# A change to a kernel

A Trainium2 kernel in raw Bass. Each change is traced through the code before it is run; then its result is given, and at the end why.

## The inputs

The reference program's inputs, by name, type and shape:

~~~text
x: float32 [16, 128, 256]
ctx_768: float32 [16, 128, 192]
mask_BxS_bk0: bool [16, 128]
g_xattn: float32 [1]
g_ffn: float32 [1]
L0_xattn_Wq: float32 [256, 256]
L0_xattn_Wkv: float32 [512, 192]
L0_ffn_w_router: float32 [256, 8]
L0_ffn_fc1_w: float32 [8, 256, 512]
L0_ffn_fc2_w: float32 [8, 256, 256]
L0_ffn_gate_w: float32 [256, 512]
L0_ffn_up_w: float32 [256, 512]
L0_ffn_down_w: float32 [512, 256]
~~~

## The kernel

This version passes the check below. Parts that the changes do not touch are left out, as marked.

~~~python
from contextlib import ExitStack
import numpy as np
import concourse.bass as bass
from concourse import mybir
ALU = mybir.AluOpType
ACT = mybir.ActivationFunctionType
F32 = mybir.dt.float32
F32R = mybir.dt.float32r
BF16 = mybir.dt.bfloat16
I32 = mybir.dt.int32
U32 = mybir.dt.uint32
U8 = mybir.dt.uint8
# ... lines 13 to 22 left out
CLAMPED = "the tables are clamped to this range on the chip"
# ... lines 24 to 36 left out
def build_program(nc, x, ctx_t, mask, gates, wq, wk, wv, w_router, fc1, fc2, gate_w, up_w, down_w, out):
    T, D = x.shape
    B = T // P
    G = B // 2
    TG = 2 * P
    HK = P // 2
    E = w_router.shape[2]
    FI = fc1.shape[2] // 2
    ISH = gate_w.shape[2]
    R = T + P
    NULL_ROW = E * R
    NT = (2 * T + E * (P - 1)) // P
# ... lines 49 to 51 left out
    NCH = B // CH
    NJ = ISH // P
    xs = nc.dram_tensor("dispatched", (NULL_ROW + P, ROW), F32, kind="Internal").ap()
    ys = nc.dram_tensor("expert_rows", (2 * T, D), F32, kind="Internal").ap()
    x_view = x.rearrange("(b p) d -> p b d", p=P)
    out_view = out.rearrange("(b p) d -> p b d", p=P)
    y_view = ys.rearrange("(p b k) d -> p b k d", p=P, k=2)
    with ExitStack() as es:
        start = {}
        def sb(name, shape, dt=F32):
            start[name] = (nc.sbuf_base + 31) // 32 * 32
            return es.enter_context(nc.sbuf_tensor(name, shape, dt))
        def over(name, place, shape, words=0):
            return nc.alloc_sbuf_tensor_at(name, shape, F32R, offset=start[place] + 4 * words)
# ... lines 66 to 77 left out
        fc1_s = sb("fc1_s", [P, 2 * E, 2 * FI])
        fc2_s = sb("fc2_s", [P, 2 * E, D])
        gate_s = sb("gate_s", [P, 2, ISH])
        up_s = sb("up_s", [P, 2, ISH])
        down_s = sb("down_s", [P, NJ, D])
        x_all = sb("x_all", [P, B, D])
        xt_all = sb("xt_all", [P, 2, T])
        ctx_s = sb("ctx_s", [P, 2, 2, TG])
        work = sb("work", [P, 14 * D + 32])
        xn = work[:, 0:2 * D].rearrange("p (j d) -> p j d", j=2)
        xn_t = work[:, 2 * D:4 * D].rearrange("p (k t) -> p k t", k=2)
        q_rest, k_rest = work[:, 4 * D:6 * D], work[:, 6 * D:8 * D]
        q_pc = work[:, 8 * D:11 * D].bitcast(BF16).rearrange("p (s t) -> p s t", s=3)
        k_pc = work[:, 11 * D:14 * D].bitcast(BF16).rearrange("p (s t) -> p s t", s=3)
        stacks = sb("stacks", [P, 2, 2, HEADS, TG], BF16)
        q_st, k_st = stacks[:, 0], stacks[:, 1]
        v_s = sb("v_s", [P, 2, 2, VW * HEADS])
        probs = sb("probs", [P, 4, 8, P])
        hid_0 = sb("hid_0", [P, NJ, CH * P])
        sig_0 = sb("sig_0", [P, 2, CH * P])
        pc_1 = hid_0[:, :, :].rearrange("p j t -> p (j t)").bitcast(BF16)
        q_pc1 = pc_1[:, 0:6 * D].rearrange("p (s t) -> p s t", s=3)
        k_pc1 = pc_1[:, 6 * D:12 * D].rearrange("p (s t) -> p s t", s=3)
        q_rest1, k_rest1 = sig_0[:, 0, :], sig_0[:, 1, :]
        def q_homes(g):
# ... lines 103 to 109 stand in the diff
            return g - 1 if g >= 3 else 0
        ident = sb("ident", [P, P])
        ident_b = sb("ident_b", [P, P], BF16)
        before = sb("before", [P, P], BF16)
        ones_b = sb("ones_b", [P, P], BF16)
        ones_r = sb("ones_r", [1, P])
        mask_u = sb("mask_u", [P, B // 4], U32)
        mask_f = sb("mask_f", [P, B])
        gate_r = sb("gate_r", [1, 2])
        tg = sb("tg", [P, 2])
        mhalf = sb("mhalf", [P, B])
        st1 = sb("st1", [P, B, 6])
        mv1 = sb("mv1", [P, B, 2])
        ve1 = sb("ve1", [P, B])
        rs1 = sb("rs1", [P, B])
        rm1 = sb("rm1", [P, B])
        nm1 = sb("nm1", [P, B])
# ... lines 127 to 180 left out
        fc1_hi, fc1_lo = over("fc1_hi", "stacks", [P, 2 * E, 2 * FI]), over("fc1_lo", "fc1_s", [P, 2 * E, 2 * FI])
        fc2_hi, fc2_lo = over("fc2_hi", "probs", [P, 2 * E, D]), over("fc2_lo", "fc2_s", [P, 2 * E, D])
        gate_hi, gate_lo = over("gate_hi", "work", [P, 2, ISH]), over("gate_lo", "gate_s", [P, 2, ISH])
        up_hi, up_lo = over("up_hi", "work", [P, 2, ISH], 2 * ISH), over("up_lo", "up_s", [P, 2, ISH])
        down_hi, down_lo = over("down_hi", "work", [P, NJ, D], 4 * ISH), over("down_lo", "down_s", [P, NJ, D])
# ... lines 186 to 218 left out
        y_out = v_s[:, :, :, :].rearrange("p a b c -> p (a b c)")[:, 0:4 * D].rearrange("p (r c) -> p r c", r=4)
        dst_u = slot_u[:, 0, :]
        ps = es.enter_context(nc.psum_tensor("ps", [P, 8, 512], F32))
        ps_s = ps[:, 0:2, :].rearrange("p b (h t) -> p (b h) t", h=4)
        ps_t = ps[:, 2:4, :].rearrange("p b (h t) -> p (b h) t", h=4)
        ps_o = ps[:, 4, :]
        ps_kq = ps[:, 5, :]
        ps_q = [ps[:, 2, :], ps[:, 3, :]]
        ps_n1 = ps[:, 4, :]
        ps_v = ps[:, 6, :]
        ps_c = ps[:, 7, :]
        ps_x = ps_c.rearrange("p (k t) -> p k t", k=2)
# ... lines 231 to 237 stand in the diff
            s_done00 s_done01 s_done10 s_done11 max_ok00 max_ok01 max_ok10 max_ok11 pieces_ok0 pieces_ok1
            maxt_done0 maxt_done1 maxt_ok0 maxt_ok1 rows_in0 rows_in1
            st_done00 st_done01 st_done10 st_done11 probs_ok00 probs_ok01 probs_ok10 probs_ok11
            pv_done00 pv_done01 pv_done10 pv_done11 ot_ok0 ot_ok1 ot_done0 ot_done1 o_read0 o_read1
            ln2_var0 ln2_var1 rs2_ok0 rs2_ok1 xn2_ok0 xn2_ok1 dup_ok0 dup_ok1
            x2t_done xt_ok router_done lg_read dif_ok ex_ok oh_ok w_ok pos_done pos_read slots_ok cum_ok
            scat0 scat1 scat_first table_ok words_ok pads_ok pad_out dve_link pool_link
            g0_done u0_done sig_read hid0_ok gu_done sil_ok hid_ok down_done base_ok
            tile_in0 tile_in1 tile_in2 tile_in3 xst_done xst_ok h_done silm_ok act_ok actt_done actt_ok y_done y_ok
            dst_ok ysc0 ysc1 ysc2 ysc3 y_in0 y_in1 y_in2 y_in3 y_half y_added sig_ok out_done
            fhi_ok flo_ok high_ok low_ok xlo_ok prod_ok hhi_ok f2hi_ok f2lo_ok ahi_ok""".split()
        S = {n: sem(n) for n in names}
        def four(name):
# ... lines 251 to 259 stand in the diff
        k_done, q_done, v_done, v_ok = S["k_done"], S["q_done"], S["v_done"], S["v_ok"]
        k_ok, q_ok = [S["k1_ok"], S["k2_ok"], S["k3_ok"]], [S["q1_ok"], S["q2_ok"], S["q3_ok"]]
        kr_ok, qr_ok, nm_ok = S["kr_ok"], S["qr_ok"], S["nm_ok"]
        g0_done, u0_done, sig_taken, hid0_ok = S["g0_done"], S["u0_done"], S["sig_read"], S["hid0_ok"]
        ctx_in, qst, kst, rows_in, scat = two("ctx_in"), two("qst"), two("kst"), two("rows_in"), two("scat")
        khi = two("khi")
        s_done, max_ok, st_done, probs_ok, pv_done = (four("s_done"), four("max_ok"), four("st_done"),
                                                      four("probs_ok"), four("pv_done"))
        pieces_ok, maxt_done, maxt_ok = two("pieces_ok"), two("maxt_done"), two("maxt_ok")
        ot_ok, ot_done, o_read, ln2_var = two("ot_ok"), two("ot_done"), two("o_read"), two("ln2_var")
        rs2_ok, xn2_ok, dup_ok = two("rs2_ok"), two("xn2_ok"), two("dup_ok")
        x2t_done, xt_ok, router_done, lg_read = S["x2t_done"], S["xt_ok"], S["router_done"], S["lg_read"]
        dif_ok, ex_ok, oh_ok, w_ok = S["dif_ok"], S["ex_ok"], S["oh_ok"], S["w_ok"]
        pos_done, pos_read, slots_ok, cum_ok = S["pos_done"], S["pos_read"], S["slots_ok"], S["cum_ok"]
        scat_first = S["scat_first"]
        table_ok, words_ok, pad_out = S["table_ok"], S["words_ok"], S["pad_out"]
        pads_ok = S["pads_ok"]
        dve_link, pool_link = S["dve_link"], S["pool_link"]
        gu_done, sil_ok, hid_ok, down_done, base_ok = (S["gu_done"], S["sil_ok"], S["hid_ok"], S["down_done"],
                                                       S["base_ok"])
        tile_in = [S[f"tile_in{r}"] for r in range(4)]
        ysc = [S[f"ysc{r}"] for r in range(4)]
        y_got, y_half = [S[f"y_in{c}"] for c in range(4)], S["y_half"]
        xst_done, xst_ok, h_done, silm_ok, act_ok = (S["xst_done"], S["xst_ok"], S["h_done"], S["silm_ok"],
                                                     S["act_ok"])
        actt_done, actt_ok, y_done, y_ok, dst_ok = (S["actt_done"], S["actt_ok"], S["y_done"], S["y_ok"],
                                                    S["dst_ok"])
        fhi_ok, flo_ok, high_ok, low_ok = S["fhi_ok"], S["flo_ok"], S["high_ok"], S["low_ok"]
        f2hi_ok, f2lo_ok, ahi_ok = S["f2hi_ok"], S["f2lo_ok"], S["ahi_ok"]
        xlo_ok, prod_ok, hhi_ok = S["xlo_ok"], S["prod_ok"], S["hhi_ok"]
        y_added, sig_ok, out_done = S["y_added"], S["sig_ok"], S["out_done"]
# ... lines 291 to 294 left out
        def live(g):
            return 0 <= g < G
# ... lines 297 to 314 left out
        def _(sp):
            sp.dma_start(x_all[:, 0:2, :], x_view[:, 0:2, :]).then_inc(x_in0, 16)
            def load_ctx(g):
                if g >= 3:
                    sp.wait_ge(k_done, g - 1)
                    sp.wait_ge(v_done, g - 1)
                sp.dma_start(ctx_home(g), ctx_t[:, :, TG * g:TG * g + TG]).then_inc(ctx_in[g % 2], 16)
# ... lines 322 to 324 left out
                        for h in range(2):
                            sp.wait_ge(st_done[j][h], g - 1)
            def stack_k(g, piece):
                sp.wait_ge(k_ok[piece], g + 1)
                for p, row in K_ROWS:
                    if p == piece and not (p == 0 and (g or row == K_ROWS[2][1])):
                        sp.dma_start(k_st[row:PIECES * HD:PIECES, g % 2].rearrange("p h t -> p (h t)"),
                                     k_homes(g)[0][:, p, :]).then_inc(kst[g % 2], 16)
            def stack_q(g, piece):
                sp.wait_ge(q_ok[piece], g + 1)
                for p, row in Q_ROWS:
# ... lines 336 to 341 stand in the diff
                    sp.wait_ge(st_done[j][0], g - 1)
                    sp.wait_ge(st_done[j][1], g - 1)
                sp.dma_start(q_st[PIECES * HD:PIECES * HD + 3, g % 2, :, P * j:P * j + P],
                             mx_t[:, j, :]).then_inc(rows_in[j], 16)
            load_ctx(0)
            sp.dma_start(mask_u[:, :], mask).then_inc(small_in, 16)
            sp.dma_start(gate_r[:, :], gates).then_inc(small_in, 16)
            sp.dma_start(wv_s[:, :, :], wv).then_inc(wv_in, 16)
            sp.dma_start(x_all[:, 2:4, :], x_view[:, 2:4, :]).then_inc(x_in1, 16)
            load_ctx(1)
# ... lines 352 to 358 stand in the diff
            stack_q(0, 1)
            stack_q(0, 2)
            stack_k(1, 1)
            stack_k(1, 2)
# ... lines 363 to 371 stand in the diff
            for s in range(4, G + 3):
                if live(s - 3):
                    max_rows(s - 3, 0)
                if live(s - 2):
                    stack_q(s - 2, 0)
                    stack_q(s - 2, 1)
                    stack_q(s - 2, 2)
                if live(s - 3):
# ... lines 380 to 385 stand in the diff
                    stack_k(s - 1, 1)
                    stack_k(s - 1, 2)
            sp.wait_ge(zero_row_ok, 1)
            sp.wait_ge(pads_ok, 1)
            pads = nc.values_load_multi_w_load_instructions(
                pad_i[0:1, :], engines=[mybir.EngineType.SP], min_val=0, max_val=NULL_ROW - P)[1]
            for e in range(E):
                sp.dma_start(xs[bass.ds(pads[e], P), :], zrow[:, :]).then_inc(pad_out, 16)
            sp.wait_ge(table_ok, 1)
            first = nc.values_load_multi_w_load_instructions(
                base_i[0:1, 0:HEAD], engines=[mybir.EngineType.SP], min_val=0, max_val=NULL_ROW,
# ... lines 397 to 400 left out
            sp.wait_ge(pad_out, 16 * E)
# ... lines 402 to 417 left out
            for c in range(NCH - 1):
                sp.wait_ge(y_added, c + 1)
                sp.wait_ge(base_ok, CH * (c + 1))
                sp.dma_start(out_view[:, CH * c:CH * c + CH, :], x_all[:, CH * c:CH * c + CH, :]).then_inc(out_done, 16)
            for t in range(0, CH, 2):
                sp.wait_ge(base_ok, B - CH + t + 1)
                sp.dma_start(out_view[:, B - CH + t, :], x_all[:, B - CH + t, :]).then_inc(out_done, 16)
            sp.wait_ge(out_done, 16 * (NCH - 1 + CH))
        @block.gpsimd
        def _(pool):
# ... lines 428 to 446 left out
            nc.gpsimd.iota(dest_i[:, :], pattern=[[-4, 2], [-2, 2], [-1, 2]], base=2 * T,
                           channel_multiplier=-2 * B).then_inc(const_ok, 1)
# ... lines 449 to 451 left out
            def power1(b0, b1, count):
                pool.wait_ge(ln1_var, count)
                nc.gpsimd.tensor_tensor(rs1[:, b0:b1], ve1[:, b0:b1], mhalf[:, b0:b1], ALU.pow).then_inc(rs1_ok, 1)
# ... lines 455 to 486 left out
                    if p == 0 and (g or row == K_ROWS[2][1]):
                        nc.gpsimd.dma_start(k_st[row:PIECES * HD:PIECES, g % 2].rearrange("p h t -> p (h t)"),
                                            k_homes(g)[0][:, p, :]).then_inc(khi[g % 2], 16)
            power1(0, 2, 1)
            power1(2, 4, 2)
            pool.wait_ge(rs1_ok, 2)
            stack_k_high(0)
            third(0, kst, k_ok[1], k_homes(0), k_ok[2])
            third(0, qst, q_ok[1], q_homes(0), q_ok[2])
            power1(4, 6, 3)
            third(1, kst, k_ok[1], k_homes(1), k_ok[2])
# ... lines 498 to 507 stand in the diff
                if live(s - 6):
                    dispatch(s - 6)
                if live(s - 3):
                    power2(s - 3, 1)
                if live(s):
                    third(s, kst, k_ok[1], k_homes(s), k_ok[2])
                    stack_k_high(s)
                    third(s, qst, q_ok[1], q_homes(s), q_ok[2])
            dispatch(G - 4)
            dispatch(G - 3)
            dispatch(G - 2)
# ... lines 519 to 521 left out
            def scatter(t):
# ... lines 523 to 530 left out
                if isinstance(t.i, int) and t.c in (1, 3):
                    c = 2 + t.c // 2
                    tokens = slice(CH * P * c, CH * P * (c + 1))
                    pool.wait_ge(high_ok, c + 2)
                    low_half(xt_lo[:, :, tokens], xt_all[:, :, tokens], xt_hi[:, 2 * c - 4:2 * c - 2, :])
            for n, (low, w, high) in enumerate(((gate_lo, gate_s, gate_hi), (up_lo, up_s, up_hi),
                                                (down_lo, down_s, down_hi))):
                pool.wait_ge(gu_done, NJ)
                pool.wait_ge(f2lo_ok, E)
                if n == 2:
                    pool.wait_ge(down_done, 2 * CH)
                pool.wait_ge(high_ok, n + 1)
                low_half(low[:, :, :], w[:, :, :], high[:, :, :])
            expert_steps(pool, scatter)
        @block.scalar
# ... lines 546 to 556 stand in the diff
                    b = 2 * g + j
                    nc.scalar.activation(xn[:, j, :], x_all[:, b, :], ACT.Identity, bias=nm1[:, b:b + 1],
                                         scale=rm1[:, b:b + 1]).then_inc(xn_ok, 1)
            def first(g, done, taken, homes, ready, whole=ps_kq):
                sa.wait_ge(done, g + 1)
                if g >= 2:
                    last = home_before(g)
                    sa.wait_ge(taken[last % 2], copied(taken, last))
                    if taken is kst:
                        sa.wait_ge(khi[last % 2], high_copied(last))
                nc.scalar.activation(homes[0][:, 0, :], whole, ACT.Copy).then_inc(ready, 1)
            def second(g, rest_ok, homes, ready):
                sa.wait_ge(rest_ok, g + 1)
                nc.scalar.activation(homes[0][:, 1, :], homes[1], ACT.Copy).then_inc(ready, 1)
            def normed_t(g):
# ... lines 572 to 578 stand in the diff
                if g == 0:
                    sa.wait_ge(v_ones_ok, 1)
                    sa.wait_ge(tanh_ok, 1)
                if g >= 2:
                    sa.wait_ge(pv_done[0][1], g - 1)
                    sa.wait_ge(pv_done[1][1], g - 1)
                dst = v_s[:, g % 2].rearrange("p j (h e) -> p j h e", e=VW)[:, :, :, 0:HD]
                nc.scalar.activation(dst, ps_v.rearrange("p (j h e) -> p j h e", j=2, h=HEADS), ACT.Copy,
                                     scale=tg[:, 0:1]).then_inc(v_ok, 1)
            def max_t(g, j):
                sa.wait_ge(maxt_done[j], g + 1)
                if g:
                    sa.wait_ge(rows_in[j], 16 * g)
                nc.scalar.activation(mx_t[:, j, :], ps_m, ACT.Copy).then_inc(maxt_ok[j], 1)
            def exp(g, j, h):
                sa.wait_ge(st_done[j][h], g + 1)
                if g:
                    sa.wait_ge(pv_done[j][h], g)
                nc.scalar.activation(probs[:, 2 * j + h], ps_t, ACT.Exp, scale=HD ** -0.5
                                     ).then_inc(probs_ok[j][h], 1)
            def heads_out(g, j):
# ... lines 600 to 602 left out
                elif g:
# ... lines 604 to 609 left out
            def tokens_t(g):
                sa.wait_ge(x2t_done, g + 1)
                nc.scalar.activation(xt_all[:, :, TG * g:TG * g + TG], ps_x, ACT.Copy).then_inc(xt_ok, 1)
# ... lines 613 to 618 left out
            def high_of_fc1(e):
                sa.wait_ge(fc1_in, 16 * E)
                nc.scalar.activation(fc1_hi[:, 2 * e:2 * e + 2, :], fc1_s[:, 2 * e:2 * e + 2, :],
# ... lines 622 to 630 left out
            nc.scalar.activation(k_f[PIECES * HD:PIECES * HD + 3, :],
                                 ones_b[PIECES * HD:PIECES * HD + 3, 0:1].broadcast_to([3, k_f.shape[1]]),
                                 ACT.Copy, scale=TWO_ONES).then_inc(kones_ok, 1)
            sa.wait_ge(gates_done, 1)
            nc.scalar.activation(tg[:, :], ps_c[:, 0:2], ACT.Tanh).then_inc(tanh_ok, 1)
            norm1(0)
            normed_t(0)
            norm1(1)
            first(0, k_done, kst, k_homes(0), k_ok[0])
            second(0, kr_ok, k_homes(0), k_ok[1])
            first(0, q_done, qst, q_homes(0), q_ok[0], ps_q[0])
            normed_t(1)
            second(0, qr_ok, q_homes(0), q_ok[1])
            sa.wait_ge(q_ok[0], 1)
            for p, row in Q_ROWS:
                if p == 0:
                    sa.dma_start(q_st[row:PIECES * HD:PIECES, 0].rearrange("p h t -> p (h t)"),
                                 q_pc[:, p, :]).then_inc(qst[0], 16)
            first(1, k_done, kst, k_homes(1), k_ok[0])
            values_in(0)
            first(1, q_done, qst, q_homes(1), q_ok[0], ps_q[1])
            second(1, kr_ok, k_homes(1), k_ok[1])
            norm1(2)
# ... lines 654 to 660 stand in the diff
            first(2, q_done, qst, q_homes(2), q_ok[0])
            exp(0, 0, 0)
            max_t(0, 1)
            exp(0, 0, 1)
            second(2, qr_ok, q_homes(2), q_ok[1])
# ... lines 666 to 672 stand in the diff
                if live(s - 5):
                    tokens_t(s - 5)
                if live(s - 2) and s > 4:
                    first(s - 2, q_done, qst, q_homes(s - 2), q_ok[0])
                if live(s - 3):
                    max_t(s - 3, 0)
                if live(s - 2):
                    values_in(s - 2)
                if live(s - 2) and s > 4:
                    second(s - 2, qr_ok, q_homes(s - 2), q_ok[1])
                if live(s - 5):
                    second_row(s - 5, 0)
                if live(s - 4):
# ... lines 686 to 692 stand in the diff
                    max_t(s - 3, 1)
                if live(s - 1):
# ... lines 695 to 700 stand in the diff
                    heads_out(s - 3, 0)
                    exp(s - 3, 1, 0)
                if live(s - 1):
                    second(s - 1, kr_ok, k_homes(s - 1), k_ok[1])
# ... lines 705 to 717 stand in the diff
                                     ACT.Copy).then_inc(f2hi_ok, 1)
            def gate_silu(c, j, bank):
                sa.wait_ge(gu_done, (c - 1) * NJ + j + 1)
                if c == 1 and j < 2:
                    sa.wait_ge(scat[1], ALL_1)
                else:
                    sa.wait_ge(hid_ok, (c - 1) * NJ + j - 1)
                nc.scalar.activation(sil_sh[:, j % 2], ps[:, bank, :], ACT.Silu).then_inc(sil_ok, 1)
            def high_half(out, w):
                nc.scalar.activation(out, w, ACT.Copy).then_inc(high_ok, 1)
            g = G - 1
            exp(g - 1, 1, 1)
# ... lines 730 to 735 left out
            exp(g, 0, 0)
            second_row(g - 2, 1)
            exp(g, 0, 1)
# ... lines 739 to 741 left out
            exp(g, 1, 0)
            tokens_t(g - 1)
            exp(g, 1, 1)
# ... lines 745 to 760 left out
            for e in range(6, E):
                high_of_fc1(e)
            for e in range(E):
# ... lines 764 to 768 left out
            high_half(gate_hi[:, :, :], gate_s[:, :, :])
            gate_silu(1, 2, BANKS_1[0][0])
            high_half(up_hi[:, :, :], up_s[:, :, :])
            gate_silu(1, 3, BANKS_1[1][0])
            high_half(down_hi[:, :, :], down_s[:, :, :])
# ... lines 774 to 818 left out
            for t in range(1, CH, 2):
                sa.wait_ge(base_ok, B - CH + t + 1)
                sa.dma_start(out_view[:, B - CH + t, :], x_all[:, B - CH + t, :]).then_inc(out_done, 16)
        @block.vector
        def _(ve):
# ... lines 824 to 836 left out
            def sums_of(b0, b1):
                for b in range(b0, b1):
                    nc.vector.bn_stats(st1[:, b, :], x_all[:, b, :]).then_inc(dve_link, 1)
                links[0] += b1 - b0
            def moments(b0, b1):
                ve.wait_ge(dve_link, links[0])
                for b in range(b0, b1):
                    nc.vector.bn_aggr(mv1[:, b, :], st1[:, b, :]).then_inc(dve_link, 1)
                links[0] += b1 - b0
                ve.wait_ge(dve_link, links[0])
                nc.vector.tensor_scalar(ve1[:, b0:b1], mv1[:, b0:b1, 1], EPS, None, ALU.add).then_inc(ln1_var, 1)
            def first_norm(b0, b1, count):
                ve.wait_ge(rs1_ok, count)
                link(nc.vector.tensor_tensor(rm1[:, b0:b1], rs1[:, b0:b1], mask_f[:, b0:b1], ALU.mult))
                nc.vector.scalar_tensor_tensor(nm1[:, b0:b1], mv1[:, b0:b1, 0], -1.0, rm1[:, b0:b1],
                                               ALU.mult, ALU.mult).then_inc(nm_ok, 1)
# ... lines 853 to 890 left out
            def residual(g, j):
                ve.wait_ge(o_read[j], g + 1)
                xb = x_all[:, 2 * g + j, :]
# ... lines 894 to 898 left out
            def norm2(g, j):
                ve.wait_ge(rs2_ok[j], g + 1)
                if g == G - 2:
                    ve.wait_ge(v_done, G)
                    ve.wait_ge(q_ok[2], G)
                elif g == 4:
                    ve.wait_ge(scat_first, 64)
                elif g == 5:
                    ve.wait_ge(scat[0], 64)
                nc.vector.tensor_scalar(rows_of[g][:, 2 * j, 0:D], x_all[:, 2 * g + j, :], mv2[:, g % 2, j, 0:1],
# ... lines 909 to 957 left out
            def weights(g):
# ... lines 959 to 969 left out
                half = 4 * (u == len(units) - 1)
                nc.vector.tensor_copy(rows_in_unit[u][:, :, D], dest_f[:, half:half + 2 * n]).then_inc(w_ok, 1)
# ... lines 972 to 975 left out
            ones = v_s[:, :, :, :].rearrange("p a j (h e) -> p (a j h) e", e=VW)[:, :, HD:HD + 1]
            nc.vector.memset(ones, 1.0).then_inc(v_ones_ok, 1)
            ve.wait_ge(x_in0, 16)
            sums_of(0, 2)
            moments(0, 2)
            ve.wait_ge(small_in, 32)
            link(nc.vector.tensor_copy(mask_f[:, :], mask_u[:, :].bitcast(U8)))
            first_norm(0, 2, 1)
            ve.wait_ge(x_in1, 16)
            sums_of(2, 4)
            moments(2, 4)
# ... lines 987 to 993 stand in the diff
            first_norm(4, 6, 3)
            rest(1, ps_q[1], q_ok[0], q_homes(1), q_ok[2], qr_ok)
            ve.wait_ge(const_ok, 11)
            nc.vector.tensor_copy(e_f[:, :], e_i[:, :]).then_inc(dve_link, 1)
            nc.vector.tensor_copy(t_f[:, :], t_i[:, :]).then_inc(dve_link, 1)
            links[0] += 2
            link(nc.vector.tensor_copy(dest_f[:, :], dest_i[:, :]))
            link(nc.vector.tensor_scalar(er_f[:, :], e_f[:, :], float(R), None, ALU.mult))
            relink()
# ... lines 1003 to 1012 stand in the diff
                    norm2(s - 4, 0)
                    norm2(s - 4, 1)
                if live(s - 5):
                    places(s - 5)
                if s == G + 1:
                    gated_0(0)
                    times_0(0)
                if live(s - 2):
                    maxima(s - 2, 0, 1)
                if live(s - 3):
                    attended(s - 3, 0)
                if live(s - 2):
                    pieces(s - 2, 0)
                if s == 2:
# ... lines 1027 to 1038 stand in the diff
                    weights(s - 5)
                if s == G + 1:
                    gated_0(1)
                if live(s - 2):
                    maxima(s - 2, 1, 1)
                if live(s - 4):
                    logits(s - 4)
# ... lines 1046 to 1058 stand in the diff
                if live(s - 3):
                    attended(s - 3, 1)
# ... lines 1061 to 1067 stand in the diff
                    ve.wait_ge(down_done, c * CH + t + 1 if c >= 1 else (t | 1) + 1)
                    xb = x_all[:, at + t, :] if isinstance(at, int) else x_all[:, bass.ds(at + t, 1), :].rearrange(
                        "p a d -> p (a d)")
                    nc.vector.scalar_tensor_tensor(xb, banks[t], tg[:, 1:2], xb, ALU.mult, ALU.add
                                                   ).then_inc(base_ok, 1)
            def times(c, j):
                ve.wait_ge(sil_ok, j + 1)
                nc.vector.tensor_tensor(hid_1[:, j, :], ps[:, BANKS_1[j % 2][1], :], sil_sh[:, j % 2], ALU.mult
                                        ).then_inc(hid_ok, 1)
            def low_of_fc1(e):
                ve.wait_ge(fhi_ok, e + 1)
                nc.vector.tensor_tensor(fc1_lo[:, 2 * e:2 * e + 2, :], fc1_s[:, 2 * e:2 * e + 2, :],
                                        fc1_hi[:, 2 * e:2 * e + 2, :].bitcast(F32), ALU.subtract).then_inc(flo_ok, 1)
            def low_of_fc2(e):
                ve.wait_ge(f2hi_ok, e + 1)
                nc.vector.tensor_tensor(fc2_lo[:, 2 * e:2 * e + 2, :], fc2_s[:, 2 * e:2 * e + 2, :],
                                        fc2_hi[:, 2 * e:2 * e + 2, :].bitcast(F32), ALU.subtract).then_inc(f2lo_ok, 1)
            def table():
# ... lines 1086 to 1109 left out
                link(nc.vector.tensor_scalar(eid_i[:, 0:NT], eid_f[:, :], float(E - 1), None, ALU.min))
# ... lines 1111 to 1152 left out
            for e in range(3, E):
# ... lines 1154 to 1208 left out
            def add_expert(c, k):
                xc = x_all[:, CH * c:CH * c + CH, :]
# ... lines 1211 to 1242 left out
        def _(pe):
            def keys_main(g):
                if g == 0:
                    pe.wait_ge(wk_in, 16)
                elif g == 1:
                    pe.wait_ge(kr_ok, 1)
                elif g == 2:
                    pe.wait_ge(kr_ok, 2)
                else:
                    pe.wait_ge(qr_ok, g)
                pe.wait_ge(ctx_in[g % 2], 16 * (g // 2 + 1))
                for c in range(2):
                    nc.tensor.matmul(ps_kq[:, TG * c:TG * c + TG], wk_s[:, 0, c, :], ctx_home(g)[:, 0, :],
                                     start=c == 0, stop=False)
            def keys_rest(g, c):
                last = nc.tensor.matmul(ps_kq[:, TG * c:TG * c + TG], wk_s[0:HK, 1, c, :], ctx_home(g)[0:HK, 1, :],
                                        start=False, stop=c == 1)
                if c:
                    last.then_inc(k_done, 1)
# ... lines 1262 to 1269 stand in the diff
                                     start=j == 0, stop=False)
            def values_rest(g, j):
                last = nc.tensor.matmul(ps_v[:, D * j:D * j + D], ctx_home(g)[HK:P, 1, P * j:P * j + P],
                                        wv_s[HK:P, 1, :], start=False, stop=j == 1)
                if j:
                    last.then_inc(v_done, 1)
            def queries(g):
                pe.wait_ge(xnt_ok, g + 1)
                if g == 0:
                    pe.wait_ge(wq_in, 16)
                elif g >= 2:
                    pe.wait_ge(kr_ok, g + 1)
                whole = ps_kq if g >= 2 else ps_q[g]
                for c in range(2):
                    for k in range(2):
                        last = nc.tensor.matmul(whole[:, TG * c:TG * c + TG], wq_s[:, k, c, :], xn_t[:, k, :],
# ... lines 1286 to 1295 stand in the diff
                        last = nc.tensor.matmul(to[:, at:at + P], xn[:, j, P * k:P * k + P], ident[:, :],
                                                is_transpose=True, start=True, stop=True)
                last.then_inc(xnt_done, 1)
            def scores(g, j, h):
                if (j, h) == (0, 0):
                    pe.wait_ge(qst[g % 2], 96 * (g // 2 + 1))
                    pe.wait_ge(kst[g % 2], copied(kst, g))
                    pe.wait_ge(khi[g % 2], high_copied(g))
                    if g:
                        pe.wait_ge(max_ok[1][1], g)
                elif h:
# ... lines 1307 to 1309 left out
                for n in range(8):
                    at = (slice(0, PIECES * HD), g % 2, 8 * h + n, slice(P * j, P * j + P))
                    last = nc.tensor.matmul(ps_s[:, n, :], q_st[at], k_st[at], start=True, stop=True)
                last.then_inc(s_done[j][h], 1)
            def max_t(g, j):
# ... lines 1315 to 1319 left out
                elif g == 0:
# ... lines 1321 to 1327 left out
            def scores_t(g, j, h):
                if h == 0:
# ... lines 1330 to 1332 left out
                    elif g:
                        pe.wait_ge(probs_ok[1][1], g)
                    else:
                        pe.wait_ge(kones_ok, 1)
# ... lines 1337 to 1339 left out
                for n in range(8):
                    at = (slice(0, PIECES * HD + 3), g % 2, 8 * h + n, slice(P * j, P * j + P))
                    last = nc.tensor.matmul(ps_t[:, n, :], k_st[at], q_st[at], start=True, stop=True)
                last.then_inc(st_done[j][h], 1)
            def values(g, j, h):
                pe.wait_ge(probs_ok[j][h], g + 1)
                if h == 0:
                    if j:
                        pe.wait_ge(o_read[0], g + 1)
                    else:
                        pe.wait_ge(v_ok, g + 1)
# ... lines 1351 to 1378 left out
            def router(g):
                if g == 0:
                    pe.wait_ge(wr_in, 16)
                pe.wait_ge(xt_ok, g + 1)
                pe.wait_ge(maxt_ok[0], min(g + 3, G))
                for j in range(2):
                    for k in range(2):
                        last = nc.tensor.matmul(ps_c[:, NV * j:NV * j + NV],
                                                xt_all[:, k, TG * g + P * j:TG * g + P * j + P], wr_s[:, k, :],
# ... lines 1388 to 1397 left out
                    at = ps_c[:, 192 + 8 * j:200 + 8 * j]
                    nc.tensor.matmul(at, before[:, :], cnt[:, j, :], start=True, stop=False)
                    for i in range(j):
                        nc.tensor.matmul(at, ones_b[:, :], cnt[:, i, :], start=False, stop=False)
                    last = nc.tensor.matmul(at, ones_b[:, :], cum[:, :], start=False, stop=True)
                if g == G - 1:
                    at = ps_c[:, 224:232]
                    nc.tensor.matmul(at, ones_b[:, :], cum[:, :], start=True, stop=False)
                    for j in range(n):
                        last = nc.tensor.matmul(at, ones_b[:, :], cnt[:, j, :], start=False, stop=j == n - 1)
                last.then_inc(pos_done, 1)
# ... lines 1409 to 1415 stand in the diff
                elif n % 4 == 0:
                    pe.wait_ge(sig_taken, j)
                elif n % 4 == 2 and j:
                    pe.wait_ge(hid0_ok, j)
                last = nc.tensor.matmul(ps[:, BANKS_0[up], :], (gate_s, up_s)[up][:, k, P * j:P * j + P],
                                        xt_all[:, k, 0:CH * P], start=k == 0, stop=k == 1)
                if k:
                    last.then_inc((g0_done, u0_done)[up], 1)
            def shared_1(n):
                j, up, k = n // 4, n // 2 % 2, n % 2
                if n == 0:
                    pe.wait_ge(xt_ok, 4)
                    pe.wait_ge(probs_ok[1][1], G)
                elif n == 4:
                    pe.wait_ge(max_ok[1][1], G)
                elif n % 4 == 0:
                    pe.wait_ge(hid_ok, j - 1)
                last = nc.tensor.matmul(ps[:, BANKS_1[j % 2][up], :], (gate_s, up_s)[up][:, k, P * j:P * j + P],
                                        xt_all[:, k, CH * P:2 * CH * P], start=k == 0, stop=k == 1)
                if n % 4 == 3:
# ... lines 1436 to 1441 stand in the diff
                                            start=i == 0, stop=i == NJ - 1)
                last.then_inc(down_done, 1)
            pe.wait_ge(cum_ok, 1)
            def warm(count):
                for n in range(count):
                    nc.tensor.matmul(ps[:, 0, 0:P], ones_b[:, :], ones_b[:, :], start=True, stop=True)
            warm(56)
            pe.wait_ge(small_in, 32)
            pe.wait_ge(const_ok, 11)
            nc.tensor.matmul(ps_c[:, 0:2], ones_r[:, :], gate_r[:, :], start=True, stop=True).then_inc(gates_done, 1)
            warm(24)
# ... lines 1453 to 1618 left out
            for i in range(NJ):
# ... lines 1620 to 1623 left out
                for t in range(CH):
                    last = nc.tensor.matmul(sums[t], hid_1[:, i, P * t:P * t + P], down_s[:, i, :],
# ... lines 1626 to 1632 left out
            def gate_up(c, j):
# ... lines 1634 to 1636 left out
                for high, low, bank in ((gate_hi, gate_lo, b), (up_hi, up_lo, 2 + b)):
                    for k in range(2):
                        cols = slice(P * j, P * j + P)
# ... lines 1640 to 1642 left out
            def down(c, j):
# ... lines 1644 to 1647 left out
                for t in range(CH):
                    rows = slice(P * t, P * t + P)
# ... lines 1650 to 1653 left out
            pe.wait_ge(fc1_in, 16 * E)
            pe.wait_ge(fc2_in, 16 * E)
            pe.wait_ge(flo_ok, E)
# ... lines 1657 to 1675 left out
            def expert_y(t, d, e):
                par = (t.c + d) % 2
                if t.c + d == 0:
                    pe.wait_ge(f2lo_ok, E)
# ... lines 1680 to 1714 left out
def kernel(x, ctx_768, mask_BxS_bk0, g_xattn, g_ffn, L0_xattn_Wq, L0_xattn_Wkv, L0_ffn_w_router,
# ... lines 1716 to 1719 left out
    def tiles(w, p):
        w = np.asarray(w)
        w = w.reshape(*w.shape[:-2], w.shape[-2] // p, p, w.shape[-1])
# ... lines 1723 to 1727 left out
    batch, seq, d = x.shape
    cy = ctx_768.shape[2]
    w_q, w_kv = np.asarray(L0_xattn_Wq), np.asarray(L0_xattn_Wkv)
    fc1, fc2 = tiles(L0_ffn_fc1_w, 128), tiles(L0_ffn_fc2_w, 128)
    arrays = {
# ... lines 1733 to 1740 left out
        "fc1": fc1.reshape(128, -1, fc1.shape[-1]),
        "fc2": fc2.reshape(128, -1, fc2.shape[-1]),
        "gate_w": tiles(L0_ffn_gate_w, 128),
        "up_w": tiles(L0_ffn_up_w, 128),
        "down_w": tiles(L0_ffn_down_w, 128),
# ... lines 1746 to 1748 left out
    args = [nc.dram_tensor(n, a.shape, mybir.dt.from_np(a.dtype), kind="ExternalInput").ap()
# ... lines 1750 to 1754 left out
~~~

## The check

Each version is built for the chip and then run in the instruction-level simulator with its race detector on. The run must end, and the outputs must be finite and agree with the reference within bounds. A version can fail by a data race, a semaphore race, a deadlock, NaN or inf, wrong values, a read of memory that it has not written, or a refusal by the build. The simulator fills memory that was never written with NaN and refuses most reads of bytes that still belong to an earlier tile.

## Change 1, to the kernel above

~~~diff
--- before.py
+++ after.py
@@ -103,7 +103,7 @@
             return (q_pc1, q_rest1) if g == 1 else (q_pc, q_rest)
         def k_homes(g):
             return (k_pc1, k_rest1) if g == 1 else (k_pc, k_rest)
-        ctx_2 = up_s[:, :, :].rearrange("p k n -> p (k n)")[:, 0:2 * TG].rearrange("p (k t) -> p k t", k=2)
+        ctx_2 = down_s[:, :, :].rearrange("p k n -> p (k n)")[:, 0:2 * TG].rearrange("p (k t) -> p k t", k=2)
         def ctx_home(g):
             return ctx_2[:, :, :] if g == 2 else ctx_s[:, g % 2]
         def home_before(g):
@@ -231,7 +231,7 @@
         ps_m = ps_c[0:3 * HEADS, 256:256 + P // 2].bitcast(BF16)
         sums_0 = [ps[:, 5 + t // 2, D * (t % 2):D * (t % 2) + D] for t in range(CH)]
         sums = [ps[:, 4 + t, 0:D] for t in range(CH)]
-        names = """x_in0 x_in1 x_rest ctx_in0 ctx_in1 wq_in wk_in wv_in kones_ok small_in wr_in ffn_in fc1_in fc2_in
+        names = """x_in0 x_in1 x_in2 x_in3 x_rest ctx_in0 ctx_in1 wq_in wk_in wv_in kones_ok small_in wr_in ffn_in down_in fc1_in fc2_in
             const_ok tanh_ok gates_done zero_row_ok v_ones_ok wr_ok
             ln1_var rs1_ok nm_ok xn_ok xnt_done xnt_ok k_done q_done v_done v_ok
             k1_ok k2_ok k3_ok q1_ok q2_ok q3_ok kr_ok qr_ok qst0 qst1 kst0 kst1 khi0 khi1
@@ -251,9 +251,10 @@
             return [[S[f"{name}{j}{h}"] for h in range(2)] for j in range(2)]
         def two(name):
             return [S[f"{name}{j}"] for j in range(2)]
-        x_in0, x_in1, x_rest = S["x_in0"], S["x_in1"], S["x_rest"]
+        x_in0, x_in1, x_in2, x_in3, x_rest = S["x_in0"], S["x_in1"], S["x_in2"], S["x_in3"], S["x_rest"]
         wq_in, wk_in, wv_in, kones_ok = S["wq_in"], S["wk_in"], S["wv_in"], S["kones_ok"]
         small_in, wr_in, ffn_in, fc1_in, fc2_in = S["small_in"], S["wr_in"], S["ffn_in"], S["fc1_in"], S["fc2_in"]
+        down_in = S["down_in"]
         const_ok, tanh_ok, gates_done, zero_row_ok = S["const_ok"], S["tanh_ok"], S["gates_done"], S["zero_row_ok"]
         v_ones_ok, wr_ok, ln1_var, rs1_ok = S["v_ones_ok"], S["wr_ok"], S["ln1_var"], S["rs1_ok"]
         xn_ok, xnt_done, xnt_ok = S["xn_ok"], S["xnt_done"], S["xnt_ok"]
@@ -336,6 +337,14 @@
                     if p == piece:
                         sp.dma_start(q_st[row:PIECES * HD:PIECES, g % 2].rearrange("p h t -> p (h t)"),
                                      q_homes(g)[0][:, p, :]).then_inc(qst[g % 2], 16)
+            def load_first(e):
+                sp.dma_start(fc1_s[:, 2 * e:2 * e + 2, :], fc1[:, 2 * e:2 * e + 2, :]).then_inc(fc1_in, 16)
+            def load_second(e):
+                sp.dma_start(fc2_s[:, 2 * e:2 * e + 2, :], fc2[:, 2 * e:2 * e + 2, :]).then_inc(fc2_in, 16)
+            def load_shared(n):
+                to, of = ((gate_s, gate_w), (up_s, up_w), (down_s, down_w))[n // 2]
+                half = slice(to.shape[1] // 2 * (n % 2), to.shape[1] // 2 * (n % 2 + 1))
+                sp.dma_start(to[:, half, :], of[:, half, :]).then_inc(ffn_in if n < 4 else down_in, 16)
             def max_rows(g, j):
                 sp.wait_ge(maxt_ok[j], g + 1)
                 if g >= 2:
@@ -352,7 +361,7 @@
             load_ctx(2)
             sp.wait_ge(wr_ok, 1)
             sp.dma_start(wr_s[:, :, 0:E], w_router).then_inc(wr_in, 16)
-            sp.dma_start(x_all[:, 4:B, :], x_view[:, 4:B, :]).then_inc(x_rest, 16)
+            sp.dma_start(x_all[:, 4:6, :], x_view[:, 4:6, :]).then_inc(x_in2, 16)
             stack_k(0, 0)
             stack_k(0, 1)
             stack_k(0, 2)
@@ -363,9 +372,11 @@
             stack_q(1, 0)
             stack_q(1, 1)
             stack_q(1, 2)
+            sp.dma_start(x_all[:, 6:8, :], x_view[:, 6:8, :]).then_inc(x_in3, 16)
+            max_rows(0, 0)
             load_ctx(3)
-            max_rows(0, 0)
             max_rows(0, 1)
+            sp.dma_start(x_all[:, 8:B, :], x_view[:, 8:B, :]).then_inc(x_rest, 16)
             stack_free(2)
             stack_k(2, 1)
             stack_k(2, 2)
@@ -380,6 +391,11 @@
                     max_rows(s - 3, 1)
                 if live(s):
                     load_ctx(s)
+                if 3 <= s < 3 + E:
+                    load_first(s - 3)
+                    load_second(s - 3)
+                if 3 <= s < 9:
+                    load_shared(s - 3)
                 if live(s - 1):
                     stack_free(s - 1)
                     stack_k(s - 1, 0)
@@ -498,10 +514,10 @@
             stack_k_high(1)
             third(1, qst, q_ok[1], q_homes(1), q_ok[2])
             third(2, kst, k_ok[1], k_homes(2), k_ok[2])
-            power1(6, 10, 4)
             third(2, qst, q_ok[1], q_homes(2), q_ok[2])
+            power1(6, 8, 4)
             stack_k_high(2)
-            power1(10, B, 5)
+            power1(8, B, 5)
             for s in range(3, G + 2):
                 if live(s - 3):
                     power2(s - 3, 0)
@@ -546,11 +562,8 @@
         def _(sa):
             sa.dma_start(wk_s[:, :, :, :], wk).then_inc(wk_in, 16)
             sa.dma_start(wq_s[:, :, :, :], wq).then_inc(wq_in, 16)
-            def load_experts(e):
-                sa.dma_start(fc1_s[:, 2 * e:2 * e + 2, :], fc1[:, 2 * e:2 * e + 2, :]).then_inc(fc1_in, 16)
-                sa.dma_start(fc2_s[:, 2 * e:2 * e + 2, :], fc2[:, 2 * e:2 * e + 2, :]).then_inc(fc2_in, 16)
             def norm1(g):
-                sa.wait_ge(nm_ok, min(g + 1, 4 if g < 5 else 5))
+                sa.wait_ge(nm_ok, min(g + 1, 5))
                 if g:
                     sa.wait_ge(xnt_done, g)
                 for j in range(2):
@@ -572,7 +585,7 @@
                 sa.wait_ge(xnt_done, g + 1)
                 if g:
                     sa.wait_ge(q_done, g)
-                nc.scalar.activation(xn_t[:, :, :], (ps_n1 if g == 1 else ps_v).rearrange("p (k t) -> p k t", k=2),
+                nc.scalar.activation(xn_t[:, :, :], (ps_n1 if g in (1, 2) else ps_v).rearrange("p (k t) -> p k t", k=2),
                                      ACT.Copy).then_inc(xnt_ok, 1)
             def values_in(g):
                 sa.wait_ge(v_done, g + 1)
@@ -654,7 +667,6 @@
             second(1, qr_ok, q_homes(1), q_ok[1])
             values_in(1)
             normed_t(2)
-            load_experts(0)
             first(2, k_done, kst, k_homes(2), k_ok[0])
             max_t(0, 0)
             second(2, kr_ok, k_homes(2), k_ok[1])
@@ -666,7 +678,6 @@
             heads_out(0, 0)
             norm1(3)
             exp(0, 1, 0)
-            load_experts(1)
             for s in range(4, G + 2):
                 if live(s - 4):
                     exp(s - 4, 1, 1)
@@ -686,7 +697,7 @@
                     heads_out(s - 4, 1)
                 if live(s - 1):
                     normed_t(s - 1)
-                if live(s):
+                if live(s) and s > 4:
                     norm1(s)
                 if live(s - 3):
                     exp(s - 3, 0, 0)
@@ -695,6 +706,8 @@
                     first(s - 1, k_done, kst, k_homes(s - 1), k_ok[0])
                 if live(s - 3):
                     exp(s - 3, 0, 1)
+                if s == 4:
+                    norm1(s)
                 if s == G + 1:
                     tanh_0(0)
                 if live(s - 3):
@@ -705,13 +718,6 @@
                 if live(s - 5):
                     second_score(s - 5)
                     second_row(s - 5, 1)
-                if live(s - 2):
-                    load_experts(s - 2)
-                if s in (5, 6, 7):
-                    to, of = ((gate_s, gate_w), (up_s, up_w), (down_s, down_w))[s - 5]
-                    sa.wait_ge(k_done, 3)
-                    sa.wait_ge(v_done, 3)
-                    sa.dma_start(to[:, :, :], of).then_inc(ffn_in, 16)
             def high_of_fc2(e):
                 sa.wait_ge(fc2_in, 16 * E)
                 nc.scalar.activation(fc2_hi[:, 2 * e:2 * e + 2, :], fc2_s[:, 2 * e:2 * e + 2, :],
@@ -987,7 +993,7 @@
             first_norm(2, 4, 2)
             rest(0, ps_kq, k_ok[0], k_homes(0), k_ok[2], kr_ok)
             rest(0, ps_q[0], q_ok[0], q_homes(0), q_ok[2], qr_ok)
-            ve.wait_ge(x_rest, 16)
+            ve.wait_ge(x_in2, 16)
             sums_of(4, 6)
             moments(4, 6)
             rest(1, ps_kq, k_ok[0], k_homes(1), k_ok[2], kr_ok)
@@ -1003,10 +1009,12 @@
             for s in range(2, G + 2):
                 if live(s - 2):
                     maxima(s - 2, 0, 0)
-                if s == 2:
-                    sums_of(6, 7)
                 if s == 3:
-                    sums_of(10, 13)
+                    ve.wait_ge(x_in3, 16)
+                    sums_of(6, 8)
+                    moments(6, 8)
+                if s == 4:
+                    first_norm(8, B, 5)
                 if live(s - 1) and s > 3:
                     rest(s - 1, ps_kq, k_ok[0], k_homes(s - 1), k_ok[2], kr_ok)
                 if live(s - 4):
@@ -1027,12 +1035,13 @@
                     rest(2, ps_kq, k_ok[0], k_homes(2), k_ok[2], kr_ok)
                 if live(s - 3):
                     residual(s - 3, 0)
+                if s == 3:
+                    first_norm(6, 8, 4)
                 if live(s - 2):
                     maxima(s - 2, 1, 0)
                 if s == 3:
-                    sums_of(13, B)
-                if s == 2:
-                    sums_of(7, 10)
+                    ve.wait_ge(x_rest, 16)
+                    sums_of(8, 10)
                 if live(s - 1) and s > 3:
                     rest(s - 1, ps_kq, q_ok[0], q_homes(s - 1), q_ok[2], qr_ok)
                 if live(s - 5):
@@ -1046,13 +1055,9 @@
                 if live(s - 2):
                     pieces(s - 2, 1)
                 if s == 2:
-                    moments(6, 10)
                     rest(2, ps_kq, q_ok[0], q_homes(2), q_ok[2], qr_ok)
-                    first_norm(6, 10, 4)
                 if s == G + 1:
                     times_0(1)
-                if s == 3:
-                    moments(10, B)
                 if live(s - 4):
                     choice(s - 4)
                     chosen(s - 4)
@@ -1061,7 +1066,8 @@
                 if live(s - 3):
                     residual(s - 3, 1)
                 if s == 3:
-                    first_norm(10, B, 5)
+                    sums_of(10, B)
+                    moments(8, B)
                 relink()
             def sum_and_add(c, at, banks):
                 for t in range(CH):
@@ -1262,8 +1268,8 @@
             def values_main(g):
                 if g == 0:
                     pe.wait_ge(wv_in, 16)
-                if g == 1:
-                    pe.wait_ge(v_ok, 1)
+                if g in (1, 2):
+                    pe.wait_ge(v_ok, g)
                 pe.wait_ge(xnt_ok, g + 1)
                 for j in range(2):
                     nc.tensor.matmul(ps_v[:, D * j:D * j + D], ctx_home(g)[:, 0, P * j:P * j + P], wv_s[:, 0, :],
@@ -1286,10 +1292,12 @@
                                                 start=k == 0, stop=k == 1)
                 last.then_inc(q_done, 1)
             def normed_t(g):
-                if g >= 2:
+                if g >= 3:
                     pe.wait_ge(v_ok, g)
+                elif g == 2:
+                    pe.wait_ge(xnt_ok, 2)
                 pe.wait_ge(xn_ok, 2 * g + 2)
-                to = ps_n1 if g == 1 else ps_v
+                to = ps_n1 if g in (1, 2) else ps_v
                 for k in range(2):
                     for j in range(2):
                         at = TG * k + P * j
@@ -1409,7 +1417,7 @@
             def shared_0(n):
                 j, up, k = n // 4, n // 2 % 2, n % 2
                 if n == 0:
-                    pe.wait_ge(ffn_in, 48)
+                    pe.wait_ge(ffn_in, 64)
                     pe.wait_ge(xt_ok, 2)
                     pe.wait_ge(v_ok, G)
                     pe.wait_ge(qr_ok, G)
@@ -1436,6 +1444,7 @@
                     last.then_inc(gu_done, 1)
             def down_0(t):
                 if t == 0:
+                    pe.wait_ge(down_in, 32)
                     pe.wait_ge(hid0_ok, NJ)
                 for i in range(NJ):
                     last = nc.tensor.matmul(sums_0[t], hid_a[:, i, P * t:P * t + P], down_s[:, i, :],
~~~

### Trace

1. Hunks, in order.
- `ctx_2` moves from `up_s` to `down_s`.
- New semaphores: `x_in2`, `x_in3`, `down_in`.
- SP gains `load_first`, `load_second`, `load_shared`. The last splits each shared weight in two halves, with n < 4 counted on `ffn_in` and n = 4, 5 on `down_in`.
- The `x_all` load is cut into blocks 4:6, 6:8 and 8:B. `max_rows(0, 0)` goes ahead of `load_ctx(3)`.
- The SP loop gains expert loads under `3 <= s < 3 + E` and shared loads under `3 <= s < 9`.
- Pool: `power1(6, 8, 4)` comes after `third(2, qst, ...)`, and `power1(8, B, 5)` follows.
- Scalar: `load_experts` and the three shared loads are removed. The `norm1` wait changes, `normed_t(2)` reads `ps_n1`, and `norm1(4)` moves.
- Vector: statistics are regrouped as 6:8 and 8:B.
- PE: `values_main(2)` waits `v_ok` 2, `normed_t(2)` writes bank 4 after `xnt_ok` 2, `shared_0(0)` waits `ffn_in` 64, and `down_0(0)` waits `down_in` 32.

2. Does `ctx_2` fit and stay alive in `down_s`? It takes 2*TG = 512 words of NJ*D. `pc_1` needs 12*D bf16 from NJ*CH*P words, and it is already a view of `hid_0`. The bound on NJ lies in constants not printed, but two rows of D = 256 words are enough. The bytes are overwritten by `load_shared(4)` and `(5)` at s = 7 and 8. Before them on SP stands `load_ctx(4)` with `wait_ge(k_done, 3)` and `wait_ge(v_done, 3)`, so the matmuls that read group 2 are done. The removed scalar waits on `k_done` and `v_done` 3 are replaced by these.

3. Norm counts. `ln1_var` goes 1 (0:2), 2 (2:4), 3 (4:6), then 4 from `moments(6, 8)` and 5 from `moments(8, B)`, both at s = 3. Pool's `power1` calls wait 4 and 5 in that order. `nm_ok` reaches 4 by `first_norm(6, 8, 4)` at s = 3 and 5 by `first_norm(8, B, 5)` at s = 4. `norm1(3)` waits min(4, 5) = 4 and `norm1(4)` waits 5. Blocks 6 and 7 are group 3, and 8 onward are groups 4 and up, so each count covers its data.

4. Could the new waits form a cycle? Vector at s = 3 waits `x_in3`, which SP issues after `stack_q(1, 2)`. That needs `q_ok[2]` of group 1, made by `rest(1, ...)` before the Vector loop. Vector then waits `rs1_ok` 4; Pool has to pass `third(2, qst, ...)` first. The scalar `second(2, qr_ok, ...)` it depends on needs Vector's `rest(2, ps_kq, q_ok[0], ...)` at s = 2, already past. `x_rest` comes after `max_rows(0, 1)`, whose maxima are from s = 2, and after `load_ctx(3)`, which waits `k_done` 2 and `v_done` 2. `rs1_ok` 5 needs Pool past `stack_k_high(2)`, a product of group 2. No cycle appears in the printed lines; the interior of `stack_free` and most of the PE order are not printed.

5. Bank 4 for `normed_t(2)`. It is `ps_n1` and also `ps_o`. The PE transpose of group 2 waits `xnt_ok` 2, so the scalar read of group 1 is over. The later writer is `values(0, 0, 0)`, which waits `probs_ok[0][0]` 1. The exp that raises it stands after scalar's `normed_t(2)`, and the ScalarE queue is strict FIFO. Bank 6: `values_main(2)` overwrites `ps_v` after `v_ok` 2, the read of group 1's values. `normed_t(3)` returns to `ps_v` with `v_ok` 3. These accesses are ordered.

6. Now the loads, with numbers. Which trips does the SP loop make? The loop header is `for s in range(4, G + 3):`. The first trip is s = 4: `load_first(1)`, `load_second(1)`, `load_shared(1)`. The guard starts at 3, but s never equals 3 in this loop, because the s = 3 work is written out by hand before it. Does that straight-line part issue index 0? The hunk at 363 gives it whole: `stack_q(1, ...)`, `x_in3`, `max_rows(0, 0)`, `load_ctx(3)`, `max_rows(0, 1)`, `x_rest`, `stack_free(2)`, `stack_k(2, 1)`, `stack_k(2, 2)`. No `load_first(0)`, `load_second(0)` or `load_shared(0)` is there. The header is line 372, directly after the hunk's last line 371.

7. Could an unprinted line issue them? Left-out lines are the same in both versions, and the three functions are new names, so an old line cannot call them. The hunk line numbers confirm no other insertion: the offset is 9 at 363 to 372 and 11 at 380 to 391, the two lines added between. The scalar copies, `load_experts(0)`, `load_experts(1)`, the loop call and the three shared loads, are all deleted.

8. Totals. `load_shared` runs for s = 4 to 8, n = 1, 2, 3, 4, 5 (the sums go to block 13 and beyond with B a multiple of CH, so G + 3 covers s = 8). `ffn_in` receives n = 1, 2, 3: 48. `down_in` receives n = 4, 5: 32. The PE waits `pe.wait_ge(ffn_in, 64)` in `shared_0(0)`, with no further increment anywhere: 48 < 64 for ever. Each of these DMAs adds its full 16 and no more. `down_in` 32 would be met.

9. The expert counts also fall short. At most e = 1 to E - 1 are loaded, giving 16*(E - 1) on `fc1_in` and `fc2_in`. The scalar `sa.wait_ge(fc1_in, 16 * E)` and `fc2_in` wait, and the PE's own waits, are never met either.

10. Does some read of the missing data come before these waits? The first half of `gate_s` is read by `shared_0`, behind `ffn_in` 64, so the NaN there is never consumed. `fc1_s` for e = 0 is read in `high_of_fc1`, behind 16*E. The hang therefore precedes a read of unwritten bytes.

11. Remaining: the `dve_link` totals in `sums_of` and `moments` are counted by `links`, and `moments(8, B)` waits for both `sums_of(8, 10)` and `sums_of(10, B)`. The halves of `gate_w` and `down_w` match their destinations in shape. Three extra semaphores join the name list.

12. Weighing. The missing index-0 loads are certain on every schedule: PE stops at `shared_0(0)` with `ffn_in` at 48, and Scalar would stop at `fc1_in`. No earlier race or bad read was found. The forecast is a hang.

Verdict before the run: it deadlocks (chance of passing: 3 in 100).

### Result

The version deadlocked.

~~~text
DeadlockException: Deadlock detected!
simulate(): machine quiescent with 6 timeline(s) still parked — deadlock:
  The program has branches, so an instruction said to be still to come may never run.
  Core 0: PE is stuck at I-4235 (EventSemaphore, just before kernel.py:1428): ffn_in (Sem113) is 48 and must be >= 64. Everything found on this core that adds to it has run; SP I-218 (DMACopy, kernel.py:347) is the last in program order.
  Core 0: PL is stuck at I-825 (TensorTensor, kernel.py:473): ln2_var0 (Sem181) is 6 and must be >= 7. DVE I-2394 (TensorScalarPtr, kernel.py:903) would add 1, but comes 21 instructions after I-2357, where DVE is stuck; 1 more instruction would add to it.
  Core 0: ACT is stuck at I-1390 (EventSemaphore, just before kernel.py:605): maxt_done1 (Sem158) is 6 and must be >= 7. PE I-4242 (Matmult, kernel.py:1334) would add 1, but comes 5 instructions after I-4235, where PE is stuck; 1 more instruction would add to it.
  Core 0: SP is stuck at I-307 (EventSemaphore, just before kernel.py:353): maxt_ok1 (Sem160) is 6 and must be >= 7. ACT I-1391 (Activation, kernel.py:605) would add 1, but comes 1 instruction after I-1390, where ACT is stuck; 1 more instruction would add to it.
  Core 0: DVE is stuck at I-2357 (EventSemaphore, just before kernel.py:877): s_done00 (Sem147) is 7 and must be >= 8. PE I-4265 (Matmult, kernel.py:1320) would add 1, but comes 25 instructions after I-4235, where PE is stuck.
~~~

## Trying a fix

Steps 6 to 8 found this fault. The message confirms it: PE is stuck before `shared_0(0)` with `ffn_in` 48 of 64. The missing 16 is `load_shared(0)`, and the index-0 expert loads of step 9 are missing by the same slip, so all three calls are supplied together.

~~~diff
--- before.py
+++ after.py
@@ -378,4 +378,7 @@
             max_rows(0, 1)
             sp.dma_start(x_all[:, 8:B, :], x_view[:, 8:B, :]).then_inc(x_rest, 16)
+            load_first(0)
+            load_second(0)
+            load_shared(0)
             stack_free(2)
             stack_k(2, 1)
~~~

`ffn_in` reaches 64, and with E no larger than G, which the removed loads suggest, `fc1_in` and `fc2_in` reach 16 * E. The calls add no wait and stand behind `load_ctx(3)` and `max_rows(0, 1)`. The main risk is a hidden race: `down_s` is now guarded by `down_in` only at `down_0(0)`, while Scalar's `high_half(down_hi[:, :, :], down_s[:, :, :])` rests on an order partly unprinted. Passing is likelier than not. Chance of passing: 77 in 100.

The patched version passed the check.

The run confirms that the three index-0 calls let every wait be met and that the check finds no race, the one feared on `down_s` included; the patched version was not run on a chip. The patch cures the fault and gives up no part of the change. Calls placed after `stack_k(2, 2)`, ahead of the loop, would supply the same counts (not run). E no larger than G was inferred from the removed loads.

## Why change 1 failed

The deciding rule is that a wait above the sum of all increments never passes. It comes from the code's arithmetic. The Trainium skill's page on debugging hangs names unsatisfiable semaphore waits as a cause, so a chip would hang too (not run). Before the change, Scalar called `load_experts(0)` and `load_experts(1)` outside its loop, and its three whole shared loads matched a wait of 48.

The trace in hindsight. One detail of step 4 does not hold: it says `q_ok[2]` of group 1 is made by `rest(1, ...)`. By the arguments, `rest` ends in `qr_ok`, the count that `second` waits for, and Pool's `third(1, qst, q_ok[1], q_homes(1), q_ok[2])` makes `q_ok[2]` (the bodies of `rest` and `third` are not printed). That call stands before `power1(6, 8, 4)` on Pool, so the finding of no cycle is unchanged.

Step 2 is also wrong that `load_shared(5)` overwrites the bytes of `ctx_2`. A bank of 512 words holds CH * P, so CH is 4, and the size of `pc_1` then asks for an NJ of at least 3. The two halves cover `down_s` only if NJ is even, so NJ is at least 4. The second half therefore starts at row 2 or later, past the two rows of `ctx_2`. Only `load_shared(4)` overwrites them, still behind the waits of `load_ctx(4)`.

Steps 6 and 8 decided the case, and step 7 excluded hidden calls. The shortage of step 9 was not reached in the failing run: Scalar stopped earlier, at `maxt_done1`, behind the stuck PE, and not at `fc1_in` as step 12 has it. The patched version supplies those calls as well, so no run shows that stall alone.

Step 4 left `stack_free` and most of the PE order open. The failing run shows no early cycle there, since it got as far as `s_done00` at 7, and the patched version ran to its end. The simulator runs settle nothing about the chip for the bank 4 order of step 5.

To carry over. When loads move from one engine's stream into another's partly unrolled loop, list the indices that the new loop really reaches, not those that its guard admits. Then compare the sum of increments with each wait on that semaphore.
